# A change to a kernel

A Trainium2 kernel in Tile for eight cores. Each change is traced through the code before it is run; then its result is given, and at the end why.

## The inputs

From the reference program:

~~~python
kernel_name = 'mk_recurrent_d1_jaxref_r4_d0d26a'
~~~

The reference program's inputs, by name, type and shape, before any split over the cores:

~~~text
L0_attn_x: bfloat16 [16, 512, 256]
L0_attn_v_w: bfloat16 [256, 256]
L0_attn_v_b: bfloat16 [256]
L0_attn_out_w: bfloat16 [256, 256]
L0_attn_out_b: bfloat16 [256]
L0_attn_qmod_w: bfloat16 [256, 16]
L0_attn_qmod_b: bfloat16 [16]
L0_attn_kmod_w: bfloat16 [256, 16]
L0_attn_kmod_b: bfloat16 [16]
L0_attn_gate_w: bfloat16 [256, 256]
L0_attn_gate_b: bfloat16 [256]
L0_attn_mod_w: bfloat16 [256, 128]
L0_attn_mod_b: bfloat16 [128]
L0_attn_mod_basis: bfloat16 [8, 16, 16]
L0_attn_freqs: bfloat16 [16, 16, 8, 2]
L0_attn_amps: bfloat16 [16, 16, 8]
L0_attn_phases: bfloat16 [16, 16, 8]
L0_attn_cq_w: bfloat16 [256, 128]
L0_attn_ck_w: bfloat16 [256, 128]
L0_attn_ffn_w1: bfloat16 [256, 1024]
L0_attn_ffn_b1: bfloat16 [1024]
L0_attn_ffn_w2: bfloat16 [1024, 256]
L0_attn_ffn_b2: bfloat16 [256]
L0_attn_ln1_g: bfloat16 [256]
L0_attn_ln1_b: bfloat16 [256]
L0_attn_ln2_g: bfloat16 [256]
L0_attn_ln2_b: bfloat16 [256]
L0_ffn_w_gate: bfloat16 [704, 256]
L0_ffn_w_up: bfloat16 [704, 256]
L0_ffn_w_down: bfloat16 [256, 704]
~~~

## The kernel

This version passes the check below. Lines that stand in the diff are not repeated here, as marked.

~~~python
import math
import numpy as np
import concourse.bass as bass
from concourse import mybir
from concourse.masks import make_identity
F32 = mybir.dt.float32
F16 = mybir.dt.float16
BF = mybir.dt.bfloat16
A = mybir.AluOpType
AF = mybir.ActivationFunctionType
AX = mybir.AxisListType
PSUM = bass.MemoryType.PSUM
ALL = ("core_a", "core_b", "hbm")
GROUPS = [list(range(8))]
S, D, H, HD, M, CR = 512, 256, 16, 16, 16, 8
NI = 704
EPS = 1e-5
BIG = float(2**22)
MASKED = -30000.0
QK_SCALE = 0.15 / math.sqrt(8.0)
def input_shard_spec():
    return {
        "L0_attn_x": (ALL, None, None),
        "L0_attn_freqs": (ALL, None, None, None),
        "L0_attn_amps": (ALL, None, None),
        "L0_attn_phases": (ALL, None, None),
        "L0_ffn_w_gate": (ALL, None),
        "L0_ffn_w_up": (ALL, None),
        "L0_ffn_w_down": (ALL, None),
    }
def kernel(tc, ins, outs):
    nc = tc.nc
    V, G, ACT, PE = nc.vector, nc.gpsimd, nc.scalar, nc.tensor
    I = {k.replace("L0_attn_", "").replace("L0_", ""): v for k, v in ins.items()}
    out = outs[0]
    pos = np.arange(S, dtype=np.float64)
    p2 = np.sign(pos) * np.sqrt(pos + 1e-6) / math.sqrt(S)
    win = np.exp(-(pos**2) / (2.0 * (S / 4.0) ** 2))
    tab = np.stack([pos / S / (2 * math.pi), p2 / (2 * math.pi), 1.5 * win]).astype(np.float32)
    tab_d = nc.inline_tensor(tab.reshape(1, 3 * S), name="postab")
    gvec_d = nc.dram_tensor("gvec", [32, 640], F16)
    with (
        tc.tile_pool(name="cst", bufs=1) as cst,
        tc.tile_pool(name="wk", bufs=2) as wk,
        tc.tile_pool(name="ov", bufs=1) as ov,
        tc.tile_pool(name="ov2", bufs=1) as ov2,
        tc.tile_pool(name="ov3", bufs=1) as ov3,
# ... lines 48 to 114 stand in the diff
        flip = cst.tile([128, 128], F16, name="flip")
        G.memset(flip[:], 0.0)
        G.affine_select(out=flip[:], in_=flip[:], compare_op=A.not_equal, fill=1.0, base=-127, pattern=[[1, 128]], channel_multiplier=1)
        ones = cst.tile([128, 512], F16, name="ones")
        V.memset(ones[:], 1.0)
        inv512 = cst.tile([128, 1], F16, name="inv512")
        V.memset(inv512[:], 1.0 / 512)
        mhalf = cst.tile([128, 8], F32, name="mhalf")
        V.memset(mhalf[:], -0.5)
        m8 = cst.tile([128, 16], F16, name="m8")
        G.memset(m8[:], 1.0)
        G.affine_select(out=m8[:], in_=m8[:], compare_op=A.is_ge, fill=0.0, base=0, pattern=[[-8, 16]], channel_multiplier=1)
        G.affine_select(out=m8[:], in_=m8[:], compare_op=A.is_ge, fill=0.0, base=7, pattern=[[8, 16]], channel_multiplier=-1)
        kmask = cst.tile([32, 8, 16], F16, name="kmask")
# ... lines 129 to 138 stand in the diff
        MAGIC = 1.5 * 2**23
        for hh in range(2):
            ua = ov.tile([128, S], F32, name=f"ua{hh}", offset=13312 + 4096 * hh)
            ub = ov.tile([128, S], F32, name=f"ub{hh}", offset=15360 + 4096 * hh)
            V.tensor_scalar(out=ua[:], in0=tab_s[:, 1, :], scalar1=f32c[:, hh, 1:2], scalar2=phs[:, hh : hh + 1], op0=A.mult, op1=A.add)
            V.scalar_tensor_tensor(out=ua[:], in0=tab_s[:, 0, :], scalar=f32c[:, hh, 0:1], in1=ua[:], op0=A.mult, op1=A.add)
# ... lines 145 to 236 stand in the diff
                    PE.matmul(pps[:, c, b : b + 1], xn16[:, 4 * b + i, 128 * c : 128 * c + 128], inv512[:], start=i == 0, stop=i == 3)
        V.tensor_copy(out=poolT[:], in_=pps[:])
        basbd = cst.tile([128, 16, 16], F16, name="basbd")
        G.tensor_tensor(out=basbd[:], in0=basr[:].rearrange("p (h m) -> p h m", m=16), in1=m8[:].unsqueeze(2).to_broadcast([128, 16, 16]), op=A.mult)
        mps = mm([128, 2])
        for c in range(2):
            PE.matmul(mps[:], mod_w[:, c, :], poolT[:, c, :], start=c == 0, stop=False)
        PE.matmul(mps[:], mod_b[:], ones[0:1, 0:2], start=False, stop=True)
        modT = cst.tile([128, 2], F16, name="modT")
        V.tensor_copy(out=modT[:], in_=mps[:])
        gps = mm([2, 256])
        for c in range(2):
            PE.matmul(gps[:], poolT[:, c, :], gate_w[:, c, :], start=c == 0, stop=False)
        PE.matmul(gps[:], ones[0:1, 0:2], gate_b[:], start=False, stop=False)
        PE.matmul(gps[:], modT[:], basbd[:].rearrange("p a b -> p (a b)"), start=False, stop=True)
# ... lines 252 to 261 stand in the diff
        wtp2 = mm([32, 8, 2], F16)
# ... lines 263 to 274 stand in the diff
        kn = mm([32, S])
        for r in range(8):
            PE.matmul(kn[:], klhs[:, r, :, :].rearrange("p a b -> p (a b)"), kmall[:, r, :], start=r == 0, stop=r == 7)
        kth = ov3.tile([32, S], F32, name="kth", offset=2048)
        ACT.activation(kth[:], kn[:], AF.Tanh, scale=3.0)
        gv = cst.tile([32, 640], F16, name="gv")
        V.memset(gv[:], MASKED)
        V.scalar_tensor_tensor(out=gv[:, 127:639], in0=kth[:], scalar=1.0, in1=tab_w[:], op0=A.add, op1=A.mult)
        nc.sync.dma_start(out=gvec_d[:], in_=gv[:])
        toep = [ov2.tile([128, 16, S], F16, name=f"toep{b}", offset=16384 * b) for b in range(2)]
# ... lines 285 to 291 stand in the diff
            G.tensor_scalar(out=waug[:, 0, c, :, 0:8], in0=cq_w[:, c, :].rearrange("p (h r) -> p h r", r=8), scalar1=QK_SCALE, scalar2=None, op0=A.mult)
            G.tensor_copy(out=waug[:, 1, c, :, 0:8], in_=ck_w[:, c, :].rearrange("p (h r) -> p h r", r=8))
            G.tensor_copy(out=waug[:, 0, c, :, 8], in_=qm_w[:, c, :])
            G.tensor_copy(out=waug[:, 1, c, :, 9], in_=km_w[:, c, :])
        baug = cst.tile([1, 2, 16, 32], F16, name="baug")
        G.memset(baug[:], 0.0)
        G.tensor_copy(out=baug[:, 0, :, 8], in_=qm_b[:])
# ... lines 299 to 304 stand in the diff
        def project(b):
            for z in range(2):
# ... lines 307 to 327 stand in the diff
                gu = ps.tile([128, 2, 512], F32, name="gu", tag="sc", bufs=2)
                for z in range(2):
                    for c in range(2):
                        PE.matmul(
                            gu[:, z, 0:352],
                            xqT[:, c, 128 * t : 128 * t + 128],
                            wall[:, 4 * half : 4 * half + 4, 176 * z + 88 * c : 176 * z + 88 * c + 88],
                            start=c == 0,
                            stop=c == 1,
                        )
                sg = wk.tile([128, 352], F32, name="sg")
                ACT.activation(sg[:], gu[:, 0, 0:352], AF.Silu)
# ... lines 340 to 369 stand in the diff
            PE.matmul(cols[:, 2 + c : 3 + c], be1_r[:, 128 * c : 128 * c + 128], one1, start=True, stop=True)
        g1c = cst.tile([128, 2], F32, name="g1c")
        V.tensor_copy(out=g1c[:], in_=cols[:, 0:2])
        be1c = cst.tile([128, 2], F16, name="be1c")
        V.tensor_copy(out=be1c[:], in_=cols[:, 2:4])
        w1s = cst.tile([128, 2, 1024], F16, name="w1s")
        diag = cst.tile([128, 2, 128], F16, name="diag")
        for c in range(2):
            V.tensor_scalar(out=w1s[:, c, :], in0=w1[:, c, :], scalar1=g1c[:, c : c + 1], scalar2=None, op0=A.mult)
            V.tensor_scalar(out=diag[:, c, :], in0=ident[:], scalar1=g1c[:, c : c + 1], scalar2=None, op0=A.mult)
        b1p = mm([128, 8])
        for f in range(8):
            for c in range(2):
                PE.matmul(b1p[:, f : f + 1], w1[:, c, 128 * f : 128 * f + 128], be1c[:, c : c + 1], start=c == 0, stop=False)
# ... lines 384 to 447 stand in the diff
        n16 = cst.tile([128, 8, D], F16, name="n16", tag="t_xqT")
        res = cst.tile([128, 2, 4, D], BF, name="res", tag="t_waug")
        every = [ov2.tile([128, 8, 4, D], BF, name=f"every{b}", offset=16384 * b) for b in range(2)]
        def post1(b):
            transpose_group(lambda i, c: ctx[:, 4 * b + i, 8 * c : 8 * c + 8, :].rearrange("p h d -> p (h d)"), ctxT[:, :, 512 * b : 512 * b + 512], 4, vcopy)
            for i in range(4):
                t = 4 * b + i
# ... lines 455 to 463 stand in the diff
            for f in range(8):
                fp = mm([128, S])
                for c in range(2):
                    PE.matmul(fp[:], w1s[:, c, 128 * f : 128 * f + 128], nT[:, c, 512 * b : 512 * b + 512], start=c == 0, stop=c == 1)
                ACT.activation(gT[:, f, 512 * b : 512 * b + 512], fp[:], AF.Gelu, bias=b1c[:, f : f + 1])
            for i in range(4):
                t = 4 * b + i
# ... lines 471 to 481 stand in the diff
            with tc.collective(replica_groups=GROUPS, shared_outs=[every[b][:]], sems=1) as cc:
                (recv,) = cc.sems
                cc.remote_dma_broadcast_einops(
                    every[b][:].rearrange("p r i d -> p r (i d)"), res[:, b].rearrange("p i d -> p (i d)"), remote_sem=recv, repeat="R p f -> S p R f"
                )
                cc.wait_inc(recv, 16, acquire=[every[b][:]])
            dst = out[:].rearrange("(r b) (i p) d -> b p r i d", b=2, p=128)[b]
            for r in range(8):
                (nc.sync if r % 2 else nc.scalar).dma_start(out=dst[:, r], in_=every[b][:, r])
# ... lines 491 to 504 stand in the diff
        post2(0)
        post2(1)
~~~

## The check

Each version is built for the chip and then run in the instruction-level simulator with its race detector on. The run must end, and the outputs must be finite and agree with the reference within bounds. A version can fail by a data race, a semaphore race, a deadlock, NaN or inf, wrong values, a read of memory that it has not written, or a refusal by the build. The simulator fills memory that was never written with NaN and refuses most reads of bytes that still belong to an earlier tile. Tile gives a tile its slot at its first write; tiles of one tag take their slots in the order in which the code first writes them, while other ready work may be reordered; a deadlock over slots is found when the kernel is built.

## Change 1, to the kernel above

~~~diff
--- before.py
+++ after.py
@@ -48,67 +48,59 @@
         tc.tile_pool(name="ps", bufs=2, space=PSUM) as ps,
     ):
         def mm(shape, dt=F32, name="mm"):
-            return ps.tile(shape, dt, name=name, tag="mm", bufs=2)
+            return ps.tile(shape, dt, name=name, tag="mm", bufs=3)
         xin = cst.tile([128, 8, D], BF, name="xin")
         xsrc = I["x"][:].flatten_outer_dims().rearrange("(t p) d -> p t d", p=128)
-        nc.sync.dma_start(out=xin[:, 0:4, :], in_=xsrc[:, 0:4, :])
-        nc.scalar.dma_start(out=xin[:, 4:8, :], in_=xsrc[:, 4:8, :])
         tab_s = ov.tile([128, 2, S], F32, name="tab_s", offset=9216)
         tab_w = cst.tile([32, S], F32, name="tab_w")
         fr = cst.tile([128, 2, 2], BF, name="fr")
         amp = cst.tile([128, 2], BF, name="amp")
         ph = cst.tile([128, 2], BF, name="ph")
-        nc.gpsimd.dma_start(out=fr[:], in_=I["freqs"][:].rearrange("h m w c -> (m w) h c"))
-        nc.gpsimd.dma_start(out=ph[:], in_=I["phases"][:].rearrange("h m w -> (m w) h"))
-        nc.gpsimd.dma_start(out=amp[:], in_=I["amps"][:].rearrange("h m w -> (m w) h"))
-        nc.sync.dma_start(
+        wraw = ov2.tile([128, 768], BF, name="wraw", offset=0)
+        V.memset(wraw[:], 0.0)
+        nc.scalar.dma_start(out=fr[:], in_=I["freqs"][:].rearrange("h m w c -> (m w) h c"))
+        nc.sync.dma_start(out=xin[:, 0:4, :], in_=xsrc[:, 0:4, :])
+        nc.scalar.dma_start(out=ph[:], in_=I["phases"][:].rearrange("h m w -> (m w) h"))
+        nc.sync.dma_start(out=xin[:, 4:8, :], in_=xsrc[:, 4:8, :])
+        nc.gpsimd.dma_start(
             out=tab_s[:].rearrange("p a b -> p (a b)"), in_=tab_d[:, 0 : 2 * S].partition_broadcast(128)[:, 0, :]
         )
-        nc.sync.dma_start(out=tab_w[:], in_=tab_d[:, 2 * S :].partition_broadcast(32)[:, 0, :])
-        wraw = ov2.tile([128, 768], BF, name="wraw", offset=0)
-        V.memset(wraw[:], 0.0)
         nc.scalar.dma_start(out=wraw[0:88, 0:256], in_=I["ffn_w_gate"][:])
-        nc.scalar.dma_start(out=wraw[0:88, 256:512], in_=I["ffn_w_up"][:])
+        nc.sync.dma_start(out=wraw[0:88, 256:512], in_=I["ffn_w_up"][:])
         for j in range(3):
             n = 256 if j < 2 else 192
-            nc.sync.dma_start(out=wraw[32 * j : 32 * j + 32, 512 : 512 + n], in_=I["ffn_w_down"][:][:, 256 * j : 256 * j + n])
-        def load_chunks(name, nch, n, eng):
+            (nc.gpsimd if j == 2 else nc.scalar).dma_start(out=wraw[32 * j : 32 * j + 32, 512 : 512 + n], in_=I["ffn_w_down"][:][:, 256 * j : 256 * j + n])
+        nc.gpsimd.dma_start(out=amp[:], in_=I["amps"][:].rearrange("h m w -> (m w) h"))
+        def load_chunks(name, nch, n):
             t = cst.tile([128, nch, n], BF, name=name + "_s")
-            eng.dma_start(out=t[:], in_=I[name][:].rearrange("(c p) n -> p c n", p=128))
+            nc.sync.dma_start(out=t[:], in_=I[name][:].rearrange("(c p) n -> p c n", p=128))
             return t
-        gate_w = load_chunks("gate_w", 2, 256, nc.sync)
-        mod_w = load_chunks("mod_w", 2, 128, nc.sync)
-        cq_w = load_chunks("cq_w", 2, 128, nc.scalar)
-        ck_w = load_chunks("ck_w", 2, 128, nc.scalar)
-        qm_w = load_chunks("qmod_w", 2, 16, nc.scalar)
-        km_w = load_chunks("kmod_w", 2, 16, nc.scalar)
-        v_w = load_chunks("v_w", 2, 256, nc.sync)
-        out_w = load_chunks("out_w", 2, 256, nc.sync)
-        w1 = load_chunks("ffn_w1", 2, 1024, nc.sync)
-        w2 = load_chunks("ffn_w2", 8, 256, nc.sync)
-        basr = cst.tile([128, 256], BF, name="basr")
-        for h in range(16):
-            (nc.sync if h % 2 else nc.scalar).dma_start(
-                out=basr[8 * h : 8 * h + 8, :], in_=I["mod_basis"][:].rearrange("r h m -> r (h m)")
-            )
         def load_row(name, n):
             t = cst.tile([1, n], BF, name=name + "_r")
             nc.sync.dma_start(out=t[:], in_=I[name][:].unsqueeze(0))
             return t
+        mod_w = load_chunks("mod_w", 2, 128)
+        mod_b = load_row("mod_b", 128)
+        gate_w = load_chunks("gate_w", 2, 256)
         gate_b = load_row("gate_b", 256)
-        mod_b = load_row("mod_b", 128)
+        basr = cst.tile([128, 256], BF, name="basr")
+        nc.sync.dma_start(out=basr[:], in_=I["mod_basis"][:].rearrange("r h m -> r (h m)").partition_broadcast(16))
+        cq_w = load_chunks("cq_w", 2, 128)
+        ck_w = load_chunks("ck_w", 2, 128)
+        qm_w = load_chunks("qmod_w", 2, 16)
+        km_w = load_chunks("kmod_w", 2, 16)
         qm_b = load_row("qmod_b", 16)
         km_b = load_row("kmod_b", 16)
+        nc.sync.dma_start(out=tab_w[:], in_=tab_d[:, 2 * S :].partition_broadcast(32)[:, 0, :])
+        v_w = load_chunks("v_w", 2, 256)
         v_b = load_row("v_b", 256)
-        out_b = load_row("out_b", 256)
-        b1_r = load_row("ffn_b1", 1024)
-        b2_r = load_row("ffn_b2", 256)
-        g1_r = load_row("ln1_g", 256)
-        be1_r = load_row("ln1_b", 256)
-        g2bc = cst.tile([128, 256], BF, name="g2bc")
-        b2bc = cst.tile([128, 256], BF, name="b2bc")
-        nc.sync.dma_start(out=g2bc[:], in_=I["ln2_g"][:].unsqueeze(0).partition_broadcast(128)[:, 0, :])
-        nc.sync.dma_start(out=b2bc[:], in_=I["ln2_b"][:].unsqueeze(0).partition_broadcast(128)[:, 0, :])
+        def late_loads():
+            g2bc = cst.tile([128, 256], BF, name="g2bc")
+            b2bc = cst.tile([128, 256], BF, name="b2bc")
+            nc.sync.dma_start(out=g2bc[:], in_=I["ln2_g"][:].unsqueeze(0).partition_broadcast(128)[:, 0, :])
+            nc.sync.dma_start(out=b2bc[:], in_=I["ln2_b"][:].unsqueeze(0).partition_broadcast(128)[:, 0, :])
+            return [g2bc, b2bc, load_chunks("out_w", 2, 256), load_row("out_b", 256), load_row("ln1_g", 256), load_row("ln1_b", 256),
+                    load_row("ffn_b1", 1024), load_row("ffn_b2", 256), load_chunks("ffn_w1", 2, 1024), load_chunks("ffn_w2", 8, 256)]
         ACT.preload_act_table(AF.Silu)
         ident = cst.tile([128, 128], F16, name="ident")
         make_identity(nc, ident[:])
@@ -129,10 +121,50 @@
         G.memset(kmask[:], 1.0)
         G.affine_select(out=kmask[:], in_=kmask[:], compare_op=A.is_ge, fill=0.0, base=0, pattern=[[32, 8], [-16, 16]], channel_multiplier=1)
         G.affine_select(out=kmask[:], in_=kmask[:], compare_op=A.is_ge, fill=0.0, base=15, pattern=[[-32, 8], [16, 16]], channel_multiplier=-1)
+        def rstd(var, n, name):
+            rs = wk.tile([128, n], F32, name="rs" + name)
+            G.tensor_scalar(out=rs[:], in0=var, scalar1=EPS, scalar2=None, op0=A.add)
+            G.tensor_tensor(out=rs[:], in0=rs[:], in1=mhalf[:, 0:n], op=A.pow)
+            return rs
+        def stats(srcs, name):
+            mv = wk.tile([128, len(srcs), 2], F32, name="mv" + name)
+            for i, s in enumerate(srcs):
+                st = wk.tile([128, 6], F32, name="st" + name, bufs=4)
+                V.bn_stats(out=st[:], in_=s)
+                V.bn_aggr(out=mv[:, i, :], in_=st[:])
+            return mv, rstd(mv[:, :, 1], len(srcs), name)
+        def quant(src, dst, y, m, sc, ri):
+            P, N = src.shape
+            blk = lambda ap: ap.rearrange("p (a b) -> p a b", b=16)
+            wide = lambda ap: ap.unsqueeze(2).to_broadcast([P, N // 16, 16])
+            V.tensor_reduce(out=sc, in_=blk(src), axis=AX.X, op=A.max, apply_absolute_value=True)
+            V.tensor_scalar(out=sc, in0=sc, scalar1=(1.0 + 3e-7) / 6.0, scalar2=1e-12, op0=A.mult, op1=A.max)
+            V.reciprocal(out=ri, in_=sc)
+            V.tensor_tensor(out=blk(y), in0=blk(src), in1=wide(ri), op=A.mult)
+            ACT.activation(m, y, AF.Abs, scale=BIG)
+            G.tensor_scalar(out=sc, in0=sc, scalar1=-1.0, scalar2=None, op0=A.mult)
+            V.scalar_tensor_tensor(out=y, in0=m, scalar=1.5 * BIG, in1=y, op0=A.max, op1=A.add)
+            V.scalar_tensor_tensor(out=y, in0=m, scalar=1.5 * BIG, in1=y, op0=A.max, op1=A.subtract)
+            G.tensor_tensor(out=blk(dst), in0=blk(y), in1=wide(sc), op=A.mult)
+        def transpose_group(src_fn, dst, n_t, evac):
+            tp = mm([128, 2, 512], F16)
+            for i in range(n_t):
+                for c in range(2):
+                    PE.transpose(tp[:, c, 128 * i : 128 * i + 128], src_fn(i, c), ident[:])
+            evac(dst, tp[:])
+        vcopy = lambda o, i: V.tensor_copy(out=o, in_=i)
+        acopy = lambda o, i: ACT.copy(o, i)
+        xn32 = ov2.tile([128, 8, D], F32, name="xn32", offset=16384)
+        xn16 = cst.tile([128, 8, D], F16, name="xn16")
+        xnT = cst.tile([128, 2, 1024], F16, name="xnT", tag="t_xnT")
+        xqT = cst.tile([128, 2, 1024], F16, name="xqT", tag="t_xqT")
+        xq = cst.tile([128, 8, D], F16, name="xq", tag="t_xq")
         phs = cst.tile([128, 2], F32, name="phs")
         V.tensor_scalar(out=phs[:], in0=ph[:], scalar1=1.0 / (2 * math.pi), scalar2=None, op0=A.mult)
         f32c = cst.tile([128, 2, 2], F32, name="f32c")
         V.tensor_copy(out=f32c[:], in_=fr[:])
+        amp32 = cst.tile([128, 2], F32, name="amp32")
+        V.tensor_copy(out=amp32[:], in_=amp[:])
         ampbd = cst.tile([128, 2, 2, 16], F16, name="ampbd")
         G.memset(ampbd[:], 0.0)
         sins = ov3.tile([128, 2, S], F16, name="sins", offset=0)
@@ -145,92 +177,53 @@
             V.tensor_scalar(out=ub[:], in0=ua[:], scalar1=MAGIC, scalar2=-MAGIC, op0=A.add, op1=A.add)
             V.tensor_tensor(out=ua[:], in0=ua[:], in1=ub[:], op=A.subtract)
             ACT.activation(sins[:, hh, :], ua[:], AF.Sin, scale=6.283185)
-            amp32 = wk.tile([128, 1], F32, name="amp32")
-            V.tensor_copy(out=amp32[:], in_=amp[:, hh : hh + 1])
-            V.tensor_scalar(out=ampbd[:, hh, hh, :], in0=m8[:], scalar1=amp32[:], scalar2=None, op0=A.mult)
+            V.tensor_scalar(out=ampbd[:, hh, hh, :], in0=m8[:], scalar1=amp32[:, hh : hh + 1], scalar2=None, op0=A.mult)
         kps = mm([32, S])
         for hh in range(2):
             PE.matmul(kps[:], ampbd[:, hh, :, :].rearrange("p a b -> p (a b)"), sins[:, hh, :], start=hh == 0, stop=hh == 1)
         kmine = cst.tile([32, S], F16, name="kmine")
-        V.tensor_copy(out=kmine[:], in_=kps[:])
-        kmall = ov2.tile([32, 8, S], F16, name="kmall", offset=24576)
-        with tc.collective(replica_groups=GROUPS, shared_outs=[kmall[:]], sems=1) as cc:
-            (recv,) = cc.sems
-            cc.remote_dma_broadcast_einops(kmall[:], kmine[:], remote_sem=recv, repeat="R p f -> S p R f")
-            cc.wait_inc(recv, 16, acquire=[kmall[:]])
-        def quant(src, dst, P, N, pool, tag, ym=None):
-            nb = N // 16
-            blk = lambda ap: ap.rearrange("p (a b) -> p a b", b=16)
-            sc = pool.tile([128, nb], F32, name="sc" + tag)
-            ri = pool.tile([128, nb], F32, name="ri" + tag)
-            y, m = ym or [pool.tile([128, N], F32, name=n + tag) for n in "ym"]
-            V.tensor_reduce(out=sc[:P], in_=blk(src), axis=AX.X, op=A.max, apply_absolute_value=True)
-            V.tensor_scalar(out=sc[:P], in0=sc[:P], scalar1=(1.0 + 3e-7) / 6.0, scalar2=1e-12, op0=A.mult, op1=A.max)
-            V.reciprocal(out=ri[:P], in_=sc[:P])
-            G.tensor_scalar(out=sc[:P], in0=sc[:P], scalar1=-1.0, scalar2=None, op0=A.mult)
-            V.tensor_tensor(out=blk(y[:P]), in0=blk(src), in1=ri[:P].unsqueeze(2).to_broadcast([P, nb, 16]), op=A.mult)
-            ACT.activation(m[:P], y[:P], AF.Abs, scale=BIG)
-            V.scalar_tensor_tensor(out=y[:P], in0=m[:P], scalar=1.5 * BIG, in1=y[:P], op0=A.max, op1=A.add)
-            V.scalar_tensor_tensor(out=y[:P], in0=m[:P], scalar=1.5 * BIG, in1=y[:P], op0=A.max, op1=A.subtract)
-            G.tensor_tensor(out=blk(dst), in0=blk(y[:P]), in1=sc[:P].unsqueeze(2).to_broadcast([P, nb, 16]), op=A.mult)
-        w32 = ov.tile([128, 768], F32, name="w32", offset=0)
-        ACT.copy(w32[:], wraw[:])
+        acopy(kmine[:], kps[:])
         wq = ov2.tile([128, 768], F16, name="wq", offset=1536)
-        quant(w32[:], wq[:], 128, 768, cst, "w", [ov.tile([128, 768], F32, name="yw", offset=3072), ov.tile([128, 768], F32, name="mw", offset=6144)])
+        yw = ov.tile([128, 768], F32, name="yw", offset=0)
+        mw = ov.tile([128, 768], F32, name="mw", offset=3072)
+        scw = cst.tile([128, 2, 48], F32, name="scw")
+        quant(wraw[:], wq[:], yw[:], mw[:], scw[:, 0, :], scw[:, 1, :])
         wmine = cst.tile([128, 544], F16, name="wmine")
         wtp = mm([128, 352], F16)
         for half in range(2):
             for c in range(2):
                 o = half * 176 + c * 88
                 PE.transpose(wtp[:, o : o + 88], wq[0:88, half * 256 + c * 128 : half * 256 + c * 128 + 128], ident[0:88, 0:88])
-        V.tensor_copy(out=wmine[:, 0:352], in_=wtp[:])
+        acopy(wmine[:, 0:352], wtp[:])
+        wtd = [mm([128, 64], F16) for _ in range(3)]
         for j in range(3):
-            wtd = mm([128, 64], F16)
             for k in range(2):
                 PE.transpose(
-                    wtd[:, 32 * k : 32 * k + 32],
+                    wtd[j][:, 32 * k : 32 * k + 32],
                     wq[32 * j : 32 * j + 32, 512 + 128 * k : 640 + 128 * k],
                     ident[32 * j : 32 * j + 32, 32 * j : 32 * j + 32],
                     tile_position=(32 * j, 0),
                 )
-            V.tensor_copy(out=wmine[:, 352 + 64 * j : 416 + 64 * j], in_=wtd[:])
+            acopy(wmine[:, 352 + 64 * j : 416 + 64 * j], wtd[j][:])
+        kmall = ov2.tile([32, 8, S], F16, name="kmall", offset=8192)
         wall = cst.tile([128, 8, 544], F16, name="wall")
-        with tc.collective(replica_groups=GROUPS, shared_outs=[wall[:]], sems=1) as cc:
-            (recv,) = cc.sems
-            cc.remote_dma_broadcast_einops(wall[:], wmine[:], remote_sem=recv, repeat="R p f -> S p R f")
-            cc.wait_inc(recv, 16, acquire=[wall[:]])
-        xn32 = ov2.tile([128, 8, D], F32, name="xn32", offset=16384)
-        xn16 = cst.tile([128, 8, D], F16, name="xn16")
-        xnT = cst.tile([128, 2, 1024], F16, name="xnT", tag="t_xnT")
-        xqT = cst.tile([128, 2, 1024], F16, name="xqT", tag="t_xqT")
+        with tc.collective(replica_groups=GROUPS, shared_outs=[kmall[:], wall[:]], sems=2) as cc:
+            cc.remote_dma_broadcast_einops(kmall[:], kmine[:], remote_sem=cc.sems[0], repeat="R p f -> S p R f")
+            cc.remote_dma_broadcast_einops(wall[:], wmine[:], remote_sem=cc.sems[1], repeat="R p f -> S p R f")
+            cc.wait_inc(cc.sems[0], 16, acquire=[kmall[:]])
+            cc.wait_inc(cc.sems[1], 16, acquire=[wall[:]])
+        mxs = [ov2.tile([128, 1024], F32, name=f"mx{b}", offset=24576 + 4096 * b) for b in range(2)]
+        scx = cst.tile([128, 2, 2, 64], F32, name="scx")
         poolT = cst.tile([128, 2, 2], F16, name="poolT")
         pps = mm([128, 2, 2])
-        def ln_stats(srcs, name):
-            n = len(srcs)
-            mv = wk.tile([128, n, 2], F32, name="mv" + name)
-            rs = wk.tile([128, n], F32, name="rs" + name)
-            for i, s in enumerate(srcs):
-                st = wk.tile([128, 6], F32, name="st" + name)
-                V.bn_stats(out=st[:], in_=s)
-                V.bn_aggr(out=mv[:, i, :], in_=st[:])
-            G.tensor_scalar(out=rs[:], in0=mv[:, :, 1], scalar1=EPS, scalar2=None, op0=A.add)
-            G.tensor_tensor(out=rs[:], in0=rs[:], in1=mhalf[:, 0:n], op=A.pow)
-            return mv, rs
-        def transpose_group(src_fn, dst, n_t, evac):
-            tp = mm([128, 2, 512], F16)
-            for i in range(n_t):
-                for c in range(2):
-                    PE.transpose(tp[:, c, 128 * i : 128 * i + 128], src_fn(i, c), ident[:])
-            evac(dst, tp[:])
-        vcopy = lambda o, i: V.tensor_copy(out=o, in_=i)
-        acopy = lambda o, i: ACT.copy(o, i)
-        xq = cst.tile([128, 8, D], F16, name="xq", tag="t_xq")
+        mrs = [stats([xin[:, 4 * b + i, :] for i in range(4)], "0") for b in range(2)]
         for b in range(2):
-            mv, rs = ln_stats([xin[:, 4 * b + i, :] for i in range(4)], "0")
+            mv, rs = mrs[b]
+            nb = wk.tile([128, 4], F32, name="nb0")
+            V.scalar_tensor_tensor(out=nb[:], in0=mv[:, :, 0], scalar=-1.0, in1=rs[:], op0=A.mult, op1=A.mult)
             for i in range(4):
-                t = 4 * b + i
-                V.tensor_scalar(out=xn32[:, t, :], in0=xin[:, t, :], scalar1=mv[:, i, 0:1], scalar2=rs[:, i : i + 1], op0=A.subtract, op1=A.mult)
-                V.tensor_scalar(out=xn16[:, t, :], in0=xin[:, t, :], scalar1=mv[:, i, 0:1], scalar2=rs[:, i : i + 1], op0=A.subtract, op1=A.mult)
+                ACT.activation(xn32[:, 4 * b + i, :], xin[:, 4 * b + i, :], AF.Identity, scale=rs[:, i : i + 1], bias=nb[:, i : i + 1])
+            G.tensor_copy(out=xn16[:, 4 * b : 4 * b + 4, :], in_=xn32[:, 4 * b : 4 * b + 4, :])
             transpose_group(lambda i, c: xn16[:, 4 * b + i, 128 * c : 128 * c + 128], xnT[:, :, 512 * b : 512 * b + 512], 4, acopy)
             for c in range(2):
                 for i in range(4):
@@ -252,10 +245,14 @@
         gview = gps[:].rearrange("p (h m) -> p h m", m=16)
         gmx = cst.tile([2, 16], F32, name="gmx")
         gex = cst.tile([2, 16, 16], F32, name="gex")
+        gde = cst.tile([2, 16, 16], F32, name="gde")
         wts = cst.tile([2, 16, 16], F16, name="wts")
         V.tensor_reduce(out=gmx[:], in_=gview, axis=AX.X, op=A.max)
         V.tensor_tensor(out=gex[:], in0=gview, in1=gmx[:].unsqueeze(2).to_broadcast([2, 16, 16]), op=A.subtract)
-        ACT.activation(gex[:], gex[:], AF.Exp)
+        ACT.activation(gex[:], gex[:], AF.Tanh, scale=0.5)
+        V.tensor_scalar(out=gde[:], in0=gex[:], scalar1=-1.0, scalar2=1.0, op0=A.mult, op1=A.add)
+        V.reciprocal(out=gde[:], in_=gde[:])
+        V.scalar_tensor_tensor(out=gex[:], in0=gex[:], scalar=1.0, in1=gde[:], op0=A.add, op1=A.mult)
         V.tensor_reduce(out=gmx[:], in_=gex[:], axis=AX.X, op=A.add)
         V.reciprocal(out=gmx[:], in_=gmx[:])
         V.tensor_tensor(out=wts[:], in0=gex[:], in1=gmx[:].unsqueeze(2).to_broadcast([2, 16, 16]), op=A.mult)
@@ -263,12 +260,10 @@
         wflat = wts[:].rearrange("p a b -> p (a b)")
         for r in range(8):
             PE.transpose(wtp2[:, r, :], wflat[:, 32 * r : 32 * r + 32], ident[0:2, 0:2])
-        wT = cst.tile([32, 8, 2], F16, name="wT")
-        V.tensor_copy(out=wT[:], in_=wtp2[:])
         klhs = cst.tile([32, 8, 2, 16], F16, name="klhs")
         V.tensor_tensor(
             out=klhs[:],
-            in0=wT[:].unsqueeze(3).to_broadcast([32, 8, 2, 16]),
+            in0=wtp2[:].unsqueeze(3).to_broadcast([32, 8, 2, 16]),
             in1=kmask[:].unsqueeze(2).to_broadcast([32, 8, 2, 16]),
             op=A.mult,
         )
@@ -285,7 +280,8 @@
         for q in range(8):
             base = gvec_d[:]
             src = bass.AP(tensor=base.tensor, offset=base.offset + 4 * q * 640, ap=[[1, 128], [640, 4], [1, S]])
-            (nc.sync if q % 2 else nc.scalar).dma_start(out=toep[q // 4][:, 4 * (q % 4) : 4 * (q % 4) + 4, :], in_=src)
+            nc.sync.dma_start(out=toep[q // 4][:, 4 * (q % 4) : 4 * (q % 4) + 4, :], in_=src)
+        g2bc, b2bc, out_w, out_b, g1_r, be1_r, b1_r, b2_r, w1, w2 = late_loads()
         waug = cst.tile([128, 2, 2, 16, 32], F16, name="waug", tag="t_waug")
         G.memset(waug[:], 0.0)
         for c in range(2):
@@ -299,6 +295,13 @@
         G.memset(baug[:, 0, :, 9], 1.0)
         G.memset(baug[:, 1, :, 8], 1.0)
         G.tensor_copy(out=baug[:, 1, :, 9], in_=km_b[:])
+        one1 = ones[0:1, 0:1]
+        bcp = mm([128, 8])
+        for z in range(2):
+            for g in range(4):
+                PE.matmul(bcp[:, 4 * z + g : 4 * z + g + 1], baug[:, z, 4 * g : 4 * g + 4, :].rearrange("p a b -> p (a b)"), one1, start=True, stop=True)
+        bcol = cst.tile([128, 8], F32, name="bcol")
+        V.tensor_copy(out=bcol[:], in_=bcp[:])
         qk = cst.tile([128, 2, 2, 4, S], F16, name="qk", tag="t_qk")
         vaug = cst.tile([128, 8, 16, 17], F16, name="vaug")
         G.memset(vaug[:, :, :, 16], 1.0)
@@ -307,21 +310,22 @@
                 for g in range(4):
                     pj = mm([128, S])
                     for c in range(2):
-                        PE.matmul(pj[:], waug[:, z, c, 4 * g : 4 * g + 4, :].rearrange("p a b -> p (a b)"), xnT[:, c, 512 * b : 512 * b + 512], start=c == 0, stop=False)
-                    PE.matmul(pj[:], baug[:, z, 4 * g : 4 * g + 4, :].rearrange("p a b -> p (a b)"), ones[0:1, :], start=False, stop=True)
-                    (acopy if g % 2 else vcopy)(qk[:, z, b, g, :], pj[:])
+                        PE.matmul(pj[:], waug[:, z, c, 4 * g : 4 * g + 4, :].rearrange("p a b -> p (a b)"), xnT[:, c, 512 * b : 512 * b + 512], start=c == 0, stop=c == 1)
+                    bc = bcol[:, 4 * z + g : 4 * z + g + 1]
+                    if z:
+                        V.tensor_scalar(out=qk[:, z, b, g, :], in0=pj[:], scalar1=bc, scalar2=None, op0=A.add)
+                    else:
+                        ACT.activation(qk[:, z, b, g, :], pj[:], AF.Identity, bias=bc)
             for i in range(4):
                 t = 4 * b + i
                 vp = mm([128, D])
                 for c in range(2):
-                    PE.matmul(vp[:], xnT[:, c, 128 * t : 128 * t + 128], v_w[:, c, :], start=c == 0, stop=False)
-                PE.matmul(vp[:], ones[0:1, 0:128], v_b[:], start=False, stop=True)
+                    PE.matmul(vp[:], xnT[:, c, 128 * t : 128 * t + 128], v_w[:, c, :], start=c == 0, stop=c == 1)
                 acopy(vaug[:, t, :, 0:16], vp[:].rearrange("p (h d) -> p h d", d=16))
         def quant_x(b):
-            for i in range(4):
-                t = 4 * b + i
-                quant(xn32[:, t, :], xq[:, t, :], 128, D, wk, "x")
-            transpose_group(lambda i, c: xq[:, 4 * b + i, 128 * c : 128 * c + 128], xqT[:, :, 512 * b : 512 * b + 512], 4, vcopy)
+            flat = lambda ap: ap[:, 4 * b : 4 * b + 4, :].rearrange("p t d -> p (t d)")
+            quant(flat(xn32[:]), flat(xq[:]), flat(xn32[:]), mxs[b][:], scx[:, b, 0, :], scx[:, b, 1, :])
+            transpose_group(lambda i, c: xq[:, 4 * b + i, 128 * c : 128 * c + 128], xqT[:, :, 512 * b : 512 * b + 512], 4, acopy)
         hbuf = ov.tile([128, 8, NI], F32, name="hbuf", offset=0)
         def gate_up(t):
             for half in range(2):
@@ -340,30 +344,52 @@
                 V.tensor_tensor(out=hbuf[:, t, 352 * half : 352 * half + 352], in0=sg[:], in1=gu[:, 1, 0:352], op=A.mult)
         ub = cst.tile([128, 8, D], F16, name="ub16")
         wb = cst.tile([128, 8, D], F16, name="wb16")
-        hq = cst.tile([128, 2, 768], F16, name="hq")
+        hq = cst.tile([128, 4, 768], F16, name="hq")
         G.memset(hq[:], 0.0)
-        def down(t):
-            quant(hbuf[:, t, :], hq[:, t % 2, 0:NI], 128, NI, wk, "h")
-            tp = mm([128, 6, 128], F16)
-            for k in range(6):
-                PE.transpose(tp[:, k, :], hq[:, t % 2, 128 * k : 128 * k + 128], ident[:])
-            hqT = wk.tile([128, 6, 128], F16, name="hqT")
-            V.tensor_copy(out=hqT[:], in_=tp[:])
-            dp = mm([128, D])
-            for k in range(6):
-                PE.matmul(dp[:], hqT[:, k, :], wall[:, :, 352 + 32 * k : 384 + 32 * k], start=k == 0, stop=k == 5)
-            th = wk.tile([128, D], F32, name="th")
-            ACT.activation(th[:], dp[:], AF.Tanh, scale=0.5)
-            s2 = wk.tile([128, D], F32, name="s2")
-            V.scalar_tensor_tensor(out=s2[:], in0=th[:], scalar=1.0, in1=dp[:], op0=A.add, op1=A.mult)
-            G.tensor_tensor(out=ub[:, t, :], in0=s2[:], in1=g2h[:], op=A.mult)
-            G.tensor_tensor(out=s2[:], in0=s2[:], in1=b2h[:], op=A.mult)
-            G.tensor_tensor(out=wb[:, t, :], in0=s2[:], in1=xin[:, t, :], op=A.add)
+        hqv = hq[:].rearrange("p t f -> p (t f)")
+        def down(t0):
+            ib = 2 * (t0 // 2 % 2)
+            mh = wk.tile([128, 2 * NI], F32, name="mh", bufs=2)
+            sch = wk.tile([128, 2, 88], F32, name="sch", bufs=2)
+            flat = hbuf[:, t0 : t0 + 2, :].rearrange("p t f -> p (t f)")
+            blk = lambda ap: ap.rearrange("p (a b) -> p a b", b=16)
+            wide = lambda ap: ap.unsqueeze(2).to_broadcast([128, 88, 16])
+            sc, ri = sch[:, 0, :], sch[:, 1, :]
+            V.tensor_reduce(out=sc, in_=blk(flat), axis=AX.X, op=A.max, apply_absolute_value=True)
+            V.tensor_scalar(out=sc, in0=sc, scalar1=(1.0 + 3e-7) / 6.0, scalar2=1e-12, op0=A.mult, op1=A.max)
+            V.reciprocal(out=ri, in_=sc)
+            V.tensor_tensor(out=blk(flat), in0=blk(flat), in1=wide(ri), op=A.mult)
+            ACT.activation(mh[:], flat, AF.Abs, scale=BIG)
+            G.tensor_scalar(out=sc, in0=sc, scalar1=-1.0, scalar2=None, op0=A.mult)
+            V.scalar_tensor_tensor(out=flat, in0=mh[:], scalar=1.5 * BIG, in1=flat, op0=A.max, op1=A.add)
+            V.scalar_tensor_tensor(out=flat, in0=mh[:], scalar=1.5 * BIG, in1=flat, op0=A.max, op1=A.subtract)
+            for k in range(2):
+                G.tensor_tensor(
+                    out=blk(hq[:, ib + k, 0:NI]),
+                    in0=blk(hbuf[:, t0 + k, :]),
+                    in1=sch[:, 0, 44 * k : 44 * k + 44].unsqueeze(2).to_broadcast([128, 44, 16]),
+                    op=A.mult,
+                )
+            for t in (t0, t0 + 1):
+                tp = mm([128, 6, 128], F16)
+                for k in range(6):
+                    PE.transpose(tp[:, k, :], hq[:, ib + t - t0, 128 * k : 128 * k + 128], ident[:])
+                hqT = wk.tile([128, 6, 128], F16, name="hqT")
+                V.tensor_copy(out=hqT[:], in_=tp[:])
+                dp = mm([128, D])
+                for k in range(6):
+                    PE.matmul(dp[:], hqT[:, k, :], wall[:, :, 352 + 32 * k : 384 + 32 * k], start=k == 0, stop=k == 5)
+                th = wk.tile([128, D], F32, name="th")
+                ACT.activation(th[:], dp[:], AF.Tanh, scale=0.5)
+                s2 = wk.tile([128, D], F32, name="s2")
+                V.scalar_tensor_tensor(out=s2[:], in0=th[:], scalar=1.0, in1=dp[:], op0=A.add, op1=A.mult)
+                G.tensor_tensor(out=ub[:, t, :], in0=s2[:], in1=g2h[:], op=A.mult)
+                G.tensor_tensor(out=s2[:], in0=s2[:], in1=b2h[:], op=A.mult)
+                G.tensor_tensor(out=wb[:, t, :], in0=s2[:], in1=xin[:, t, :], op=A.add)
         g2h = cst.tile([128, D], F32, name="g2h")
         b2h = cst.tile([128, D], F32, name="b2h")
         G.tensor_scalar(out=g2h[:], in0=g2bc[:], scalar1=0.5, scalar2=None, op0=A.mult)
         G.tensor_scalar(out=b2h[:], in0=b2bc[:], scalar1=0.5, scalar2=None, op0=A.mult)
-        one1 = ones[0:1, 0:1]
         cols = mm([128, 4])
         for c in range(2):
             PE.matmul(cols[:, c : c + 1], g1_r[:, 128 * c : 128 * c + 128], one1, start=True, stop=True)
@@ -384,64 +410,69 @@
             PE.matmul(b1p[:, f : f + 1], b1_r[:, 128 * f : 128 * f + 128], one1, start=False, stop=True)
         b1c = cst.tile([128, 8], F32, name="b1c")
         V.tensor_copy(out=b1c[:], in_=b1p[:])
+        vbp = mm([128, 2])
+        for c in range(2):
+            PE.matmul(vbp[:, c : c + 1], v_b[:, 128 * c : 128 * c + 128], one1, start=True, stop=True)
+        vbc = cst.tile([128, 2], F16, name="vbc")
+        V.tensor_copy(out=vbc[:], in_=vbp[:])
+        obp = mm([1, D])
+        for c in range(2):
+            PE.matmul(obp[:], vbc[:, c : c + 1], out_w[:, c, :], start=c == 0, stop=False)
+        PE.matmul(obp[:], one1, out_b[:], start=False, stop=True)
+        ob_r = cst.tile([1, D], F16, name="ob_r")
+        V.tensor_copy(out=ob_r[:], in_=obp[:])
+        zb_r = cst.tile([1, D], F16, name="zb_r")
+        G.tensor_tensor(out=zb_r[:], in0=be1_r[:], in1=b2_r[:], op=A.add)
         ctx = cst.tile([128, 8, 16, 16], F16, name="ctx", tag="t_xq")
+        recs = cst.tile([128, 8, 4, 4], F32, name="recs")
         def attend(b):
-            for hh in range(4):
+            for un in range(4):
+                gs, hp = (2 * (un // 2), 2 * (un // 2) + 1), 2 * (un % 2)
                 cx = ps.tile([128, 4, 4, 17], F32, name="cx", tag="cx", bufs=1)
-                for pr in range(2):
-                    gs = (2 * pr, 2 * pr + 1)
-                    tiles = [ps.tile([128, 1024], F32, name="sct", tag="sc", bufs=2) for _ in gs]
-                    t3 = ps.tile([128, 512], F32, name="sc3", tag="sc3", bufs=1)
-                    ptl = [wk.tile([128, 1024], BF, name="pt", bufs=4) for _ in gs]
-                    p3 = wk.tile([128, 512], BF, name="p3")
-                    def place(gi, J):
-                        if J == 2:
-                            return t3, p3, 256 * gi
-                        return tiles[gi], ptl[gi], (0, 512, None, 896)[J]
-                    def qk_mm(gi, J):
-                        dst, _, o = place(gi, J)
-                        n = S - 128 * J
-                        g = gs[gi]
-                        return PE.matmul(
-                            dst[:, o : o + n],
-                            qk[32 * hh : 32 * hh + 32, 1, b, g, 128 * J : 128 * J + 128],
-                            qk[32 * hh : 32 * hh + 32, 0, b, g, 128 * J : S],
-                            start=J in (0, 1) or (J == 2 and gi == 0),
-                            stop=False,
-                            tile_position=(32 * hh, 0),
-                        )
-                    def toep_mm(gi, J, after):
-                        dst, _, o = place(gi, J)
-                        n = S - 128 * J
-                        mmi = PE.matmul(dst[:, o : o + n], flip[:], toep[b][:, 4 * gs[gi] + hh, 0:n], start=False, stop=J in (0, 3) or (J == 2 and gi == 1))
-                        tc.add_manual_dep(mmi.ins, after.ins.name, mybir.DependencyInfo(mybir.DependencyClass.Sync, mybir.DependencyReason.DATA), reason="row tile order")
-                    for gi in range(2):
-                        order = (0, 1, 3)
-                        qs = [qk_mm(gi, J) for J in order]
-                        if gi == 0:
-                            q2 = [qk_mm(k, 2) for k in range(2)]
-                        for J, q in zip(order, qs):
-                            toep_mm(gi, J, q)
-                        ACT.activation(ptl[gi][:], tiles[gi][:], AF.Exp)
-                        if gi == 0:
-                            for k in range(2):
-                                toep_mm(k, 2, q2[k])
-                    ACT.activation(p3[:], t3[:], AF.Exp)
-                    for gi in range(2):
-                        g = gs[gi]
+                where = {}
+                def score_tile(parts):
+                    sc = ps.tile([128, 2, 512], F32, name="sct", tag="sc", bufs=2)
+                    pt = wk.tile([128, 2, 512], BF, name="pt", bufs=7)
+                    last = {}
+                    for n, (g, J, o) in enumerate(parts):
+                        for k in range(2):
+                            r = 32 * (hp + k)
+                            last[k] = PE.matmul(
+                                sc[:, k, o : o + S - 128 * J],
+                                qk[r : r + 32, 1, b, g, 128 * J : 128 * J + 128],
+                                qk[r : r + 32, 0, b, g, 128 * J : S],
+                                start=n == 0,
+                                stop=False,
+                                tile_position=(r, 0),
+                            )
+                            where[g, k, J] = (pt, o)
+                    for k in range(2):
+                        for n, (g, J, o) in enumerate(parts):
+                            mmi = PE.matmul(sc[:, k, o : o + S - 128 * J], flip[:], toep[b][:, 4 * g + hp + k, 0 : S - 128 * J], start=False, stop=n == len(parts) - 1)
+                            tc.add_manual_dep(mmi.ins, last[k].ins.name, mybir.DependencyInfo(mybir.DependencyClass.Sync, mybir.DependencyReason.DATA), reason="row tile order")
+                    ACT.activation(pt[:], sc[:], AF.Exp)
+                def contexts(gi):
+                    for k in range(2):
                         for i in range(4):
                             for J in range(i + 1):
-                                _, pt, o = place(gi, J)
+                                pt, o = where[gs[gi], k, J]
                                 o += 128 * (i - J)
-                                PE.matmul(cx[:, g, i, :], pt[:, o : o + 128], vaug[:, 4 * b + J, 4 * g + hh, :], start=J == 0, stop=J == i)
-                rec = wk.tile([128, 4, 4], F32, name="rec")
-                V.reciprocal(out=rec[:], in_=cx[:, :, :, 16])
-                V.tensor_tensor(
-                    out=ctx[:, 4 * b : 4 * b + 4, hh::4, :].rearrange("p i g d -> p g i d"),
-                    in0=cx[:, :, :, 0:16],
-                    in1=rec[:].unsqueeze(3).to_broadcast([128, 4, 4, 16]),
-                    op=A.mult,
-                )
+                                PE.matmul(cx[:, 2 * gi + k, i, :], pt[:, k, o : o + 128], vaug[:, 4 * b + J, 4 * gs[gi] + hp + k, :], start=J == 0, stop=J == i)
+                score_tile([(gs[0], 2, 0), (gs[1], 2, 256)])
+                for gi in range(2):
+                    score_tile([(gs[gi], 0, 0)])
+                    score_tile([(gs[gi], 1, 0), (gs[gi], 3, 384)])
+                    contexts(gi)
+                rec = recs[:, 4 * b + un]
+                V.reciprocal(out=rec, in_=cx[:, :, :, 16])
+                for gi in range(2):
+                    h0 = 4 * gs[gi] + hp
+                    V.tensor_tensor(
+                        out=ctx[:, 4 * b : 4 * b + 4, h0 : h0 + 2, :].rearrange("p i k d -> p k i d"),
+                        in0=cx[:, 2 * gi : 2 * gi + 2, :, 0:16],
+                        in1=rec[:, 2 * gi : 2 * gi + 2, :].unsqueeze(3).to_broadcast([128, 2, 4, 16]),
+                        op=A.mult,
+                    )
         ctxT = cst.tile([128, 2, 1024], F16, name="ctxT", tag="t_xnT")
         nT = ov3.tile([128, 2, 1024], F16, name="nT", offset=0)
         gT = cst.tile([128, 8, 1024], F16, name="gT", tag="t_qk")
@@ -455,9 +486,9 @@
                 ap = mm([128, D])
                 for c in range(2):
                     PE.matmul(ap[:], ctxT[:, c, 128 * t : 128 * t + 128], out_w[:, c, :], start=c == 0, stop=False)
-                PE.matmul(ap[:], ones[0:1, 0:128], out_b[:], start=False, stop=False)
+                PE.matmul(ap[:], ones[0:1, 0:128], ob_r[:], start=False, stop=False)
                 PE.matmul(ap[:], ident[:], xn16[:, t, :], start=False, stop=True)
-                mv, rs = ln_stats([ap[:]], "1")
+                mv, rs = stats([ap[:]], "1")
                 V.tensor_scalar(out=n16[:, t, :], in0=ap[:], scalar1=mv[:, 0, 0:1], scalar2=rs[:, 0:1], op0=A.subtract, op1=A.mult)
             transpose_group(lambda i, c: n16[:, 4 * b + i, 128 * c : 128 * c + 128], nT[:, :, 512 * b : 512 * b + 512], 4, vcopy)
         def post2(b):
@@ -471,11 +502,10 @@
                 zp = mm([128, D])
                 for f in range(8):
                     PE.matmul(zp[:], gT[:, f, 128 * t : 128 * t + 128], w2[:, f, :], start=f == 0, stop=False)
-                PE.matmul(zp[:], ones[0:1, 0:128], be1_r[:], start=False, stop=False)
-                PE.matmul(zp[:], ones[0:1, 0:128], b2_r[:], start=False, stop=False)
+                PE.matmul(zp[:], ones[0:1, 0:128], zb_r[:], start=False, stop=False)
                 for c in range(2):
                     PE.matmul(zp[:, 128 * c : 128 * c + 128], nT[:, c, 128 * t : 128 * t + 128], diag[:, c, :], start=False, stop=c == 1)
-                mv, rs = ln_stats([zp[:]], "2")
+                mv, rs = stats([zp[:]], "2")
                 tmp = wk.tile([128, D], F32, name="tmp")
                 V.scalar_tensor_tensor(out=tmp[:], in0=zp[:], scalar=mv[:, 0, 0:1], in1=ub[:, t, :], op0=A.subtract, op1=A.mult)
                 V.scalar_tensor_tensor(out=res[:, b, i, :], in0=tmp[:], scalar=rs[:, 0:1], in1=wb[:, t, :], op0=A.mult, op1=A.add)
@@ -491,14 +521,14 @@
         quant_x(0)
         project(0)
         quant_x(1)
-        project(1)
         for t in range(8):
             gate_up(t)
+        project(1)
         attend(0)
-        for t in range(4):
+        for t in (0, 2):
             down(t)
         attend(1)
-        for t in range(4, 8):
+        for t in (4, 6):
             down(t)
         post1(0)
         post1(1)
~~~

### Trace

1. Hunks in order.
   - Hunk 1: `mm` goes to bufs=3; loads are reordered over queues; `basr` is loaded by one DMA; `late_loads` is deferred.
   - Hunk 2: `rstd`, `stats`, `quant`, `transpose_group` and several tiles move up.
   - Hunk 3: `amp32` becomes one tile; weight quant reads `wraw`; `wtd` is a list; `kmall` goes to offset 8192; one collective has two sems; `mxs` is new; LN0 moves to ACT.
   - Hunks 4 and 5: softmax through tanh; `klhs` reads PSUM.
   - Hunks 6 to 8: `toep` DMAs all on sync; bias columns `bcol`; `quant_x` over 1024 columns.
   - Hunk 9: `down` takes pairs; `hq` has 4 rows.
   - Hunks 10 to 13: `vbc`, `ob_r`, `zb_r`; `attend` by head pairs; `project(1)` after `gate_up`.

2. PSUM. Is there room for the third `mm` slot? `mm` tiles take at most 2048 B, so 3 banks. `sc` is `[128, 2, 512]` F32, 4096 B, 2 banks times 2 = 4. `cx` is 4·4·17·4 = 1088 B, 1 bank. `sc3` is gone. 3 + 4 + 1 = 8 banks, exactly the eight that the Trainium skill's PSUM page gives.

3. Loads. Does every early read have a writer? `ph`, `fr`, `amp`, `tab_s`, `xin`, `mod_w` and `v_b` are loaded under those names. `wraw` is memset first, and its pieces cover rows 0:88 columns 0:512 and three 32-row blocks from 512; the rest is zero. `late_loads` returns ten tiles, unpacked in the same order: `g2bc, b2bc, out_w, out_b, g1_r, be1_r, b1_r, b2_r, w1, w2`. All their readers come later in the code.

4. `basr`. The source is `[8, 256]`; `.partition_broadcast(16)` gives `[16, 8, 256]`, judged by `tab_d[...].partition_broadcast(128)[:, 0, :]`. The destination is `[128, 256]`. Element order: row 8h+r takes basis row r, which is what the removed loop stored. Element counts agree, 32768 each. The ranks differ, and the Trainium skill does not say whether a DMA builder asks for equal shapes. This remains a build risk, with no printed line that shows a refusal.

5. Weight quant. `src.shape` is (128, 768), giving 48 blocks, and `scw` has 48. `yw` is ov bytes 0–3072 and `mw` 3072–6144, clear of `tab_s` at 9216. `sc` is negated by G after `reciprocal` read it; the last product uses −sc times M−(M+y), so the sign is right. bf16 input into F32 output is plain conversion.

6. `wtd`. Three tiles, three slots: j=0, 1, 2 each first write a separate bank. Do different row tiles share a bank? Each `j` writes its own tile `wtd[j]`; a slot's earlier user is released by its ACT copy. No.

7. Collective. `kmall` increments `cc.sems[0]`, `wall` increments `cc.sems[1]`, each with its own `wait_inc(..., 16, ...)`. No increment can meet the other's wait. `kmall` occupies ov2 8192–16384; `wraw` and `wq` end at 3072.

8. ov2 overlap. `toep1` spans 16384–32768; `xn32` 16384–24576; `mxs` 24576–32768. The `toep1` DMAs stand in the code before `quant_x`. Can `toep1` take the bytes first? It needs `xn32` released, and a release depends on all accessors, including `quant_x(1)`. `quant_x(1)` needs `mxs[1]`, whose bytes are free since `kmall` moved. So `mxs` is allocated, used and released before `toep1` can be. Could the blocked `toep1` DMAs hold up the late loads on sync, hence `cols` on PE, hence the `mm` order before `quant_x`? Other ready work is reordered, and the late loads have their own cst tiles. No cycle on these lines.

9. LN0. `mrs` holds two `mv0` and two `rs0` at bufs=2. `nb = -mean*rs`, and Identity gives x·rs − mean·rs. `xn16` copies `xn32` before `quant_x` overwrites it in place. `pps` is first written after the first `tp`; with three slots, `tp` for b=1 still fits.

10. Gate. exp(x) = (1+tanh(x/2))/(1−tanh(x/2)) for x ≤ 0; the denominator lies in 1 to 2. At x=0 the result is 1, at large negative x it is 0. The row sum is at least 1. `klhs` has one PSUM operand, `wtp2`, read as F16, and one SBUF operand; the PSUM page allows a VectorE read of any dtype and one PSUM tensor input. Each transpose writes two F16 columns, one aligned word.

11. Biases. `bcp` writes 8 separate columns, each a complete start/stop group, so clearing bits harms no finished sum. `bcol` column 4z+g is per-partition, as the removed matmul added. V bias: attention rows sum to one after `rec`, so v_b·out_w + out_b is a constant row; `obp` is `[1,256]` from `[128,1]` and `[128,256]`, then `[1,1]` and `[1,256]`. `zb_r` is be1 + b2.

12. `attend`, un=0: gs=(0,1), hp=0. First tile: J=2 at 0 and 256, each 256 wide. Then J=0 at 0, 512 wide; J=1 at 0, 384 wide, with J=3 at 384, 128 wide. Each fills its bank of 512. Head k goes to bank k, so the two row tiles of one score tile never share a bank. `start=n == 0` clears once; n=1 writes clear columns. `toep` matmuls on the full array in bank k have a Sync dependency on `last[k]`. un=1 has hp=2, rows 64 and 96. un=3 has gs=(2,3), hp=2, heads 10–11 and 14–15. `where` has all four J before `contexts(gi)`. A unit makes 5 `pt` tiles, and 7 slots hold them; `sc` frees after each Exp. `cx` index 2gi+k matches `ctx` heads `h0 : h0 + 2`. Sixteen heads are covered by the four units.

13. `down`. t0=0: ib=0; t0=2: ib=2; t0=4: ib=0; t0=6: ib=2. 2·704/16 = 88 blocks; slices 44k are right. Columns 704:768 of all four `hq` rows are zero from the memset. Post-quant `hbuf` is not used again.

14. SBUF bytes, with small tiles at 32 B. cst: loads 26144; constants to 28032; four 4096 tiles to 44416; through `kmine` 45664; `scw`, `wmine`, `wall`, `scx` 56864; through `gv` 61856; `waug`, `baug`, `bcol` 68032; `qk`, `vaug` 88768; `ub16`, `wb16`, `hq` 103104; the rest 111424. ov 22528, ov2 32768, ov3 4096: 170816. wk: small 832, `sg` 2816, `mh` 11264, `sch` 1408, `hqT` 3072, `th`+`s2` 4096, `pt` 14336, `tmp` 2048 = 39872. Total 210688 B against about 208 KiB; about 2,100 B remain. It fits, narrowly, since the SBUF page's figure is approximate.

15. Weighing. No certain fault was met. The remaining risks are both build refusals: the `basr` shape pair and the narrow space total; behind them comes a slot cycle over `toep1`. The riskiest new access is the `mxs` write inside bytes that `toep1` later owns, closed by `quant(flat(xn32[:]), ...)` keeping `xn32` alive until `mxs` has been used. The forecast is a pass.

Verdict before the run: it passes the check (chance of passing: 75 in 100).

### Result

The version deadlocked.

~~~text
concourse.bass_interp.DeadlockException: Deadlock detected!
Tile every0_530 (needed by I-2018, InstRemoteDMABroadcastHostgenTriggerAnt from kernel.py::512) is waiting for a slot of tag 'offset=0 bytes=16384 bufs=1 align_bytes=32' of pool 'ov2' (bufs=1); all of that tag's slots are held by toep0_399.
Tile toep1_400 (needed by I-405, InstDMACopy from kernel.py::283) is waiting for a slot of tag 'offset=16384 bytes=16384 bufs=1 align_bytes=32' of pool 'ov2' (bufs=1); live tiles on the bytes of that tag's free slots: xn32_183.
If the tiles on a line above must be live at the same time, raise bufs= for their tag or give some of them another tag.
If tiles on the same bytes must be live at the same time, give one of them other bytes, for example with offset= or a larger ring window.
Core 0, ins I-536, InstActivation from kernel.py::144 deadlocked waiting for instruction I-405, InstDMACopy from kernel.py::283 to start in instruction I-536
Core 0, ins I-538, InstTensorScalarPtr from kernel.py::146 deadlocked waiting for instruction I-536, InstActivation from kernel.py::144 to complete in instruction I-538
Core 0, ins I-539, InstTensorScalarPtr from kernel.py::147 deadlocked waiting for instruction I-536, InstActivation from kernel.py::144 to complete in instruction I-539
Core 0, ins I-539, InstTensorScalarPtr from kernel.py::147 deadlocked waiting for instruction I-538, InstTensorScalarPtr from kernel.py::146 to complete in instruction I-539
Core 0, ins I-540, InstTensorTensor from kernel.py::148 deadlocked waiting for instruction I-539, InstTensorScalarPtr from kernel.py::147 to complete in instruction I-540
Core 0, ins I-542, InstMatmult from kernel.py::153 deadlocked waiting for instruction I-540, InstTensorTensor from kernel.py::148 to complete in instruction I-542
Core 0, ins I-543, InstMatmult from kernel.py::153 deadlocked waiting for instruction I-540, InstTensorTensor from kernel.py::148 to complete in instruction I-543
[cut]
~~~

## Trying a fix

The second tile line says `toep1` (I-405, line 283) wants bytes 16384–32768 of `ov2` while `xn32` is live. The first core line has I-536, an Activation at line 144, waiting for I-405 to start; the list is cut. That activation is likely the Abs in `quant`, writing `mxs[0]`. Tile keeps first writes on overlapping offset bytes in program order. `toep1` is first written by the `toep` DMAs, `mxs` only in `quant_x`, later in the code, so `mxs` at 24576 waits for `toep1`. `toep1` waits for the last use of `xn32`, which is in `quant_x(1)`: a cycle. The change's `mxs` line set it off. `every0` waits downstream. `mxs` needs bytes free of `toep1`; `ov` has them before `hbuf`, without moving any DMA.

~~~diff
--- before.py
+++ after.py
@@ -213,5 +213,5 @@
             cc.wait_inc(cc.sems[0], 16, acquire=[kmall[:]])
             cc.wait_inc(cc.sems[1], 16, acquire=[wall[:]])
-        mxs = [ov2.tile([128, 1024], F32, name=f"mx{b}", offset=24576 + 4096 * b) for b in range(2)]
+        mxs = [ov.tile([128, 1024], F32, name=f"mx{b}", offset=4096 * b) for b in range(2)]
         scx = cst.tile([128, 2, 2, 64], F32, name="scx")
         poolT = cst.tile([128, 2, 2], F16, name="poolT")
~~~

`mxs` takes `ov` bytes 0–8192, after `yw` and `mw` (0–6144), below `tab_s` at 9216, and before `hbuf`, first written in `gate_up` after both `quant_x` calls. So `quant_x` no longer waits for `toep1`, and `xn32` can be released. Neither pool grows: `ov` stays at 22528 bytes, `ov2` at 32768. The new wait of `hbuf` on `mxs[1]` closes no cycle. A later fault in `attend` or `down` may have been hidden, but a pass is likelier. Chance of passing: 84 in 100.

The patched version passed the check.

Counted from the hunk headers of change 1, line 144 is `ACT.activation(m, y, AF.Abs, scale=BIG)` in `quant`, and line 283 is the `toep` DMA. The weight call of `quant` writes `mw` in `ov`, so the activation that waits for I-405 is the write of an `mxs` tile. The run confirms that moving `mxs` off the `toep1` bytes ends the deadlock, and that nothing behind it fails the check; it was not run on a chip. The patch cures the fault. It gives up some freedom in `ov`: `mxs` now follows `yw` and `mw`, and the first write of `hbuf`, the product in `gate_up(0)`, waits for the last read of `mxs[1]` in `quant_x(1)`. The matmuls and the Silu before that product need not wait for it. Placing the four `toep1` DMAs after `quant_x(1)` would also put the first writes of `mxs` ahead of `toep1`.

## Why change 1 failed

A tile placed by offset takes its bytes at its first write, and tiles that overlap keep those first writes in program order, each waiting for the last use of the tiles written earlier on its bytes. The check states such an order for tiles of one tag; the words "to start" in the message show it at work between tiles of different tags. Before the change `quant_x` took its scratch from `wk`, so nothing that releases `xn32` had to wait behind the `toep` DMAs.

On a chip. The build stops while the instructions are being ordered, so no program exists and nothing reaches a chip.

The trace in hindsight. Step 8 reached the right place and closed it wrongly. It says "`quant_x(1)` needs `mxs[1]`, whose bytes are free since `kmall` moved. So `mxs` is allocated, used and released before `toep1` can be."

Free bytes were taken to be enough, and being blocked was taken to mean that `toep1` claims nothing. Neither was tested against the order of first writes, although the same step noted that the `toep1` DMAs stand before `quant_x`.

The earlier passing kernel also called `quant_x` after the `toep` DMAs. The move of the scratch out of `wk` was in the diff, and it was the difference to weigh.

Step 15 repeats the error as the line that "closes" the riskiest access. The `basr` DMA doubted in step 4 and the narrow space total of step 14 stand unchanged in the patched version, which passed.

To carry over. When scratch moves to a fixed offset, list every tile on those bytes by its first write in the code, not by its `tile()` call. Then check that no earlier-written tile is itself waiting for something that this scratch must help release.
